# A change to a kernel

A Trainium2 kernel in raw Bass. Each change is traced through the code before it is run; then its result is given, and at the end why.

## The inputs

From the reference program:

~~~python
kernel_name = 'mk_xattn_ffn_d1_seqx_r4_0881f4'
~~~

The reference program's inputs, by name, type and shape:

~~~text
x: float32 [4, 512, 512]
ctx_512: float32 [4, 512, 128]
L0_xattn_Wq: float32 [128, 128]
L0_xattn_Wk: float32 [128, 128]
L0_xattn_gamma_raw: float32 []
L0_ffn_router_weight: float32 [16, 512]
L0_ffn_router_bias: float32 [16]
L0_ffn_gate_up_proj: float32 [16, 512, 1024]
L0_ffn_gate_up_proj_bias: float32 [16, 1024]
L0_ffn_down_proj: float32 [16, 512, 512]
L0_ffn_down_proj_bias: float32 [16, 512]
~~~

## The kernel

This version passes the check below. Parts that the changes do not touch are left out, as marked.

~~~python
import concourse.bass as bass
from concourse import mybir
from contextlib import ExitStack
P = 128
NB, N, H = 4, 512, 512
C = 128
HEADS = 4
E, TOP_K, D = 16, 4, 512
RT = N // P
NT = NB * RT
TOKENS = NB * N
HC = H // P
KEEP = max(1, int(N * 0.3))
SIM_SCALE = 1.0 / ((C // HEADS) ** 0.5 * HEADS)
ALPHA, LIMIT = 1.702, 7.0
# ... lines 16 to 20 left out
BIG = 2.0 ** 100
UNROLL = 4
# ... lines 23 to 30 stand in the diff
    AX = mybir.AxisListType
    x_v = x.rearrange("b (r p) h -> p (b r) h", p=P)
    ctx_v = ctx_in.rearrange("b (r p) c -> p (b r) c", p=P)
    out_v = out.rearrange("b n h -> (b n) h")
    gup_v = gup.rearrange("e (c p) d -> e p c d", p=P)
    dwn_v = dwn.rearrange("e (c p) h -> e p c h", p=P)
    xn_d = nc.dram_tensor("xn_rows", [TOKENS + P, H], fp32, kind="Internal").ap()
    acc_d = nc.dram_tensor("acc_rows", [TOKENS + P, H], fp32, kind="Internal").ap()
    slot_d = nc.dram_tensor("slot_rows", [SLOTS + P, 2], u32, kind="Internal").ap()
    ctx = ExitStack()
    with ctx:
        def sb(name, shape, dt=fp32):
            return ctx.enter_context(nc.sbuf_tensor(name, shape, dt))
        def sem(name):
            return ctx.enter_context(nc.semaphore(name))
        banks = [ctx.enter_context(nc.psum_tensor(f"bank{i}", [P, 512], fp32)) for i in range(2)]
        bank67 = [ctx.enter_context(nc.psum_tensor(f"bank{i}", [P, 512], fp32)) for i in range(2, 4)]
        psG = [ctx.enter_context(nc.psum_tensor(f"gate_up_ps{i}", [P, GU], fp32)) for i in range(2)]
# ... lines 49 to 51 left out
        ps_bd = psG[1][:, 0:512]
        ps_m = psG[1][:, 512:1024]
        ps_logit = ps_m[:, 0:RT * E]
        ps_rank = ps_m[:, 64:64 + RT * E]
        ps_rw = ps_m[:, 128:128 + HC * E]
        ps_ok = ps_m[:, 256:256 + RT]
# ... lines 58 to 63 stand in the diff
        wqT, wkT = sb("wqT", [P, C]), sb("wkT", [P, C])
        rw_sb = sb("rw_sb", [E, H])
# ... lines 66 to 80 stand in the diff
        sim = sb("sim", [P, 2, RT, N])
        work = sb("work", [P, N])
        marks = sb("marks", [P, N])
        junk = sb("junk", [P, RT, N], mybir.dt.bfloat16)
# ... lines 85 to 97 left out
        st1 = sb("st1", [P, 2, RT, 6])
        mv1 = sb("mv1", [P, 2, RT, 2])
# ... lines 100 to 106 stand in the diff
        st = sb("st", [P, RT, 6])
        mv = sb("mv", [P, RT, 2])
# ... lines 109 to 119 left out
        score = sb("score", [P, RT, TOP_K])
        hot = sb("hot", [P, RT, TOP_K, E])
        hotv = sb("hotv", [P, RT, TOP_K, E])
        onehot = sb("onehot", [P, RT, E])
        before = sb("before", [P, NT + 1, E])
        dense = sb("dense", [P, RT, E])
# ... lines 126 to 160 stand in the diff
                     "a_done", "at_ps", "x1_done", "var1", "sd1", "aff1", "base_done", "var2", "sd2", "aff2",
# ... lines 162 to 173 stand in the diff
            sp.dma_start(ctx_sb[:], ctx_v).then_inc(S["ctx_in_s"], 16)
            sp.dma_start(wq_sb[:], wq).then_inc(S["const_in"], 16)
            sp.dma_start(wk_sb[:], wk).then_inc(S["const_in"], 16)
            sp.dma_start(rw_sb[:], rw).then_inc(S["const_in"], 16)
            sp.dma_start(bd_sb[:], dwnb).then_inc(S["const_in"], 16)
            sp.dma_start(rb_sb[:], rb.rearrange("(a e) -> a e", a=1).broadcast_to([P, E])).then_inc(S["const_in"], 16)
            sp.dma_start(gam[:, 0:1], gamma_raw.rearrange("(a e) -> a e", a=1).broadcast_to([P, 1])).then_inc(S["const_in"], 16)
# ... lines 181 to 213 stand in the diff
        def _(pool):
            c = S["pool_c"]
            pool.memset(ident[:], 0.0).then_inc(c, 1)
# ... lines 217 to 219 left out
            pool.affine_select(out=ident[:], in_=ident[:], compare_op=ALU.not_equal, fill=1.0, base=0,
                               pattern=[[-1, P]], channel_multiplier=1).then_inc(c, 1)
            pool.affine_select(out=lower[:], in_=lower[:], compare_op=ALU.is_gt, fill=0.0, base=0,
                               pattern=[[1, P]], channel_multiplier=-1).then_inc(c, 1)
            kw = dict(allow_small_or_imprecise_dtypes=True)
# ... lines 225 to 234 stand in the diff
            n = [0]
            def link(ins):
                n[0] += 1
                ins.then_inc(S["pchain"], 1)
                pool.wait_ge(S["pchain"], n[0])
            scattered = [0]
            def scatter(batches, count):
                for k in range(scattered[0], min(scattered[0] + count, batches * RT * TOP_K)):
                    if k == 0:
                        pool.wait_ge(S["pad_out"], 48)
                    if k % (RT * TOP_K) == 0:
                        pool.wait_ge(S["payload_done"], k // (RT * TOP_K) + 1)
                    pool.indirect_dma_start(slot_d, bass.IndirectOffsetOnAxis(slot_i[:, k:k + 1], 0),
                                            payload[:, k, :], None).then_inc(S["scat"], 16)
                    scattered[0] += 1
            for b in range(NB):
                for it, gain in enumerate(GAINS):
                    for h in range(2):
                        rr = slice(2 * h, 2 * h + 2)
                        pool.wait_ge(S["counted"], RT * (len(GAINS) * b + it) + 2 * h + 2)
                        link(pool.tensor_scalar(step_u[:, h, 0:2], signs[:, b % 2, rr], float(N - 2 * AIM),
                                                -gain / 2, ALU.add, ALU.mult))
                        link(pool.tensor_tensor(step_u[:, h, 2:4], step_u[:, h, 0:2], slope[:, b % 2, rr], ALU.mult))
                        pool.tensor_tensor(nguess[:, b % 2, rr], nguess[:, b % 2, rr], step_u[:, h, 2:4],
# ... lines 259 to 305 stand in the diff
            def link(ins):
                n[0] += 1
                ins.then_inc(S["achain"], 1)
                act.wait_ge(S["achain"], n[0])
            act.wait_ge(S["const_in"], 96)
            nc.scalar.activation(gam[:, 1:2], gam[:, 0:1], ACT.Sigmoid).then_inc(S["gam_done"], 1)
            def front(b):
# ... lines 313 to 315 left out
                nc.scalar.copy(ctxT[:], ps_q[:]).then_inc(S["ctxT_done"], 1)
# ... lines 317 to 328 left out
            def search(b):
                act.wait_ge(S["var1"], b + 1)
                nc.scalar.activation(sd1[:], mv1[:, :, :, 1], ACT.Sqrt, bias=eps_c[:]).then_inc(S["sd1"], 1)
# ... lines 332 to 334 left out
                for it in range(len(GAINS)):
                    for r in range(RT):
                        if it and r % 2 == 0:
                            act.wait_ge(S["moved"], 2 * (len(GAINS) * b + it - 1) + r // 2 + 1)
                        nc.scalar.activation(junk[:, r, :], sim[:, b % 2, r, :], ACT.Sign, bias=nguess[:, b % 2, r:r + 1],
                                             accum_out=signs[:, b % 2, r:r + 1]).then_inc(S["counted"], 1)
            def gates(b):
# ... lines 342 to 352 stand in the diff
                nc.scalar.activation(sd[:], mv[:, :, 1], ACT.Sqrt, bias=eps_c[:]).then_inc(S["sd2"], 1)
                act.wait_ge(S["aff2"], b + 1)
                if b:
                    act.wait_ge(S["xn2_out"], 16 * b)
                    act.wait_ge(S["xt_ps"], RT * b)
                for r in range(RT):
                    nc.scalar.activation(xn2[:, r, :], x1[:, r, :], ACT.Identity,
                                         bias=b2[:, r:r + 1], scale=r2[:, r:r + 1]).then_inc(S["xn2_done"], 1)
# ... lines 361 to 375 left out
            for b in range(NB):
# ... lines 377 to 379 left out
                if b + 1 < NB:
                    gates(b + 1)
                if b + 2 < NB:
# ... lines 383 to 434 stand in the diff
            pe.wait_ge(S["pool_c"], 5)
            pe.wait_ge(S["const_in"], 96)
            T_(ps_k[:, 0:P], wq_sb[:], ident[:])
            T_(ps_k[:, P:2 * P], wk_sb[:], ident[:])
            for c in range(HC):
                last = T_(ps_rw[:, c * E:(c + 1) * E], rw_sb[:, c * P:(c + 1) * P], ident[0:E, 0:E])
            last.then_inc(S["wT_ps"], 1)
            pe.wait_ge(S["ctx_in_s"], 16)
            def front(b):
                if b:
                    pe.wait_ge(S["qk_done"], 2 * b)
                for r in range(RT):
                    last = T_(ps_q[:, r * P:(r + 1) * P], ctx_sb[:, b * RT + r, :], ident[:])
# ... lines 448 to 461 left out
            for b in range(NB):
# ... lines 463 to 469 left out
                for r in range(RT):
# ... lines 471 to 473 left out
                    for j in range(RT):
                        last = T_(ps_t[r % 2][:, j * P:(j + 1) * P], A[:, j, r * P:(r + 1) * P], ident[:])
                    last.then_inc(S["at_ps"], 1)
                pe.wait_ge(S["x1_done"], RT * (b + 1))
                for r in range(RT):
# ... lines 479 to 482 left out
                    for c in range(HC):
                        last = T_(ps_t[r % 2][:, c * P:(c + 1) * P], xn2[:, r, c * P:(c + 1) * P], ident[:])
# ... lines 485 to 488 left out
                for r in range(RT):
                    for c in range(HC):
                        last = nc.tensor.matmul(ps_logit[:, r * E:(r + 1) * E], xn2T[:, r, c * P:(c + 1) * P],
# ... lines 492 to 499 left out
                for r in range(RT):
                    last = T_(ps_scT[:, r * P:(r + 1) * P], dense[:, r, :], ident[:])
# ... lines 502 to 508 left out
                if b + 2 < NB:
                    front(b + 2)
            nc.tensor.matmul(ps_rank[:, 0:E], ones[:], before[:, NT, :], start=True, stop=True).then_inc(S["cnt_ps"], 1)
            pe.wait_ge(S["table_done"], 1)
# ... lines 513 to 573 stand in the diff
            V = nc.vector
            def link(ins):
                n[0] += 1
                ins.then_inc(S["chain"], 1)
                dve.wait_ge(S["chain"], n[0])
            def send(ins):
                n[0] += 1
# ... lines 581 to 592 stand in the diff
            dve.wait_ge(S["wT_ps"], 1)
            V.tensor_copy(wqT[:], ps_k[:, 0:P]).then_inc(S["wT_done"], 1)
# ... lines 595 to 657 left out
            for b in range(NB):
# ... lines 659 to 662 left out
                for r in range(RT):
                    V.scalar_tensor_tensor(out=A[:, r, :], in0=sim[:, b % 2, r, :], scalar=thr[:, r:r + 1],
                                           in1=A[:, r, :], op0=ALU.is_ge, op1=ALU.mult).then_inc(S["a_done"], 1)
# ... lines 666 to 673 stand in the diff
                    dve.wait_ge(S["acc_out"], 16 * b)
# ... lines 675 to 681 stand in the diff
                join()
                for r in range(RT):
                    ins = V.bn_aggr(mv[:, r, :], st[:, r, :])
                    if r < RT - 1:
                        send(ins)
# ... lines 687 to 706 left out
                for r in range(RT):
                    i = RT * b + r
                    ins = V.tensor_tensor(before[:, i + 1, :], before[:, i, :], onehot[:, r, :], ALU.add)
# ... lines 710 to 729 left out
                V.tensor_copy(payload[:, sl, 1].bitcast(fp32), score[:].rearrange("p r k -> p (r k)")).then_inc(S["payload_done"], 1)
                dve.wait_ge(S["xn2_done"], RT * (b + 1))
                for r in range(RT):
                    i = RT * b + r
                    dve.wait_ge(S["bd_ps"], i + 1)
# ... lines 735 to 798 stand in the diff
_OUTS = [((4, 512, 512), "float32")]
# ... lines 800 to 810 left out
    for i, (shape, dtype) in enumerate(_OUTS):
# ... lines 812 to 816 left out
~~~

## The check

Each version is built for the chip and then run in the instruction-level simulator with its race detector on. The run must end, and the outputs must be finite and agree with the reference within bounds. A version can fail by a data race, a semaphore race, a deadlock, NaN or inf, wrong values, a read of memory that it has not written, or a refusal by the build. The simulator fills memory that was never written with NaN and refuses most reads of bytes that still belong to an earlier tile.

## Change 1, to the kernel above

~~~diff
--- before.py
+++ after.py
@@ -23,8 +23,11 @@
 TILES = -(-(TOKENS * TOP_K // P + E - 1) // UNROLL) * UNROLL
 SLOTS = E * TOKENS
 GU = 2 * D
-TABLE = TILES + 2
+WIDE = GU + H
+TABLE = TILES + 4
+LAPS = TILES // UNROLL
 def xattn_moe_kernel(nc, x, ctx_in, wq, wk, gamma_raw, rw, rb, gup, gupb, dwn, dwnb, out):
+    f32r = mybir.dt.float32r
     fp32, u32, i32 = mybir.dt.float32, mybir.dt.uint32, mybir.dt.int32
     ALU = mybir.AluOpType
     ACT = mybir.ActivationFunctionType
@@ -58,6 +61,36 @@
         ps_scT = ps_t[0][0:E, :]
         ps_x, ps_h = banks
         ps_y = bank67
+        raw_w = sb("raw_w", [P, HC, WIDE])
+        raw_b = sb("raw_b", [P, HC, GU // HC])
+        bgu = sb("bgu", [P, 2, GU])
+        gslot = sb("gslot", [P, UNROLL, 2], u32)
+        aslot = sb("aslot", [P, UNROLL, 2], u32)
+        ident = sb("ident", [P, P])
+        tile_tab = sb("tile_tab", [1, 8, TABLE], i32)
+        laps_tab = sb("laps_tab", [1, 1], i32)
+        slot_i = sb("slot_i", [P, NT * TOP_K], u32)
+        payload = sb("payload", [P, NT * TOP_K, 2], u32)
+        at = -(-nc.sbuf_base // 64) * 64
+        half_bytes = 2 * HC * WIDE * 4
+        w = nc.alloc_sbuf_tensor_at("w", [P, 2, 2, HC, WIDE], f32r, offset=at)
+        even_half = sb("even_half", [P, half_bytes // 4 + 16])
+        free = [at + 2 * half_bytes]
+        def tile_sb(name, shape, dt=fp32):
+            n = 4
+            for d in shape[1:]:
+                n *= d
+            t = nc.alloc_sbuf_tensor_at(name, shape, dt, offset=free[0])
+            free[0] += -(-n // 64) * 64
+            return t
+        xg = tile_sb("xg", [P, UNROLL, H])
+        xh, xl = tile_sb("xh", [P, 2, H], f32r), tile_sb("xl", [P, 2, H], f32r)
+        gu = tile_sb("gu", [P, GU])
+        gc, uc = tile_sb("gc", [P, D]), tile_sb("uc", [P, D])
+        sg, h1 = tile_sb("sg", [P, D]), tile_sb("h1", [P, D])
+        hb = tile_sb("hb", [P, 2, D])
+        hh, hl = tile_sb("hh", [P, 2, D], f32r), tile_sb("hl", [P, 2, D], f32r)
+        yb = tile_sb("yb", [P, 2, H])
         x_sb = sb("x_sb", [P, NT, H])
         ctx_sb = sb("ctx_sb", [P, NT, C])
         wq_sb, wk_sb = sb("wq_sb", [P, C]), sb("wk_sb", [P, C])
@@ -66,15 +99,11 @@
         rwT = sb("rwT", [P, HC * E])
         rb_sb = sb("rb_sb", [P, E])
         bd_sb = sb("bd_sb", [E, H])
-        ident = sb("ident", [P, P])
         lower = sb("lower", [P, P])
         ones = sb("ones", [P, P])
         iota_e = sb("iota_e", [P, E])
         slot0_e = sb("slot0_e", [P, E])
         token_id = sb("token_id", [P, NT], i32)
-        pad_i = sb("pad_i", [P, (SLOTS + P) // P], i32)
-        pad_rows = sb("pad_rows", [P, (SLOTS + P) // P, 2], i32)
-        zero_rows = sb("zero_rows", [P, H])
         gam = sb("gam", [P, 4])
         eps_c = sb("eps_c", [P, 1])
         ctxT, qT, kT = sb("ctxT", [P, N]), sb("qT", [P, N]), sb("kT", [P, N])
@@ -100,7 +129,10 @@
         sd1 = sb("sd1", [P, 2, RT])
         thr = sb("thr", [P, RT])
         A = sb("A", [P, RT, N])
-        base = sb("base", [P, RT, N])
+        pads = (SLOTS + P) // P
+        pad_i = A[:, 0, 0:pads].bitcast(i32)
+        pad_rows = A[:].rearrange("p r n -> p (r n)")[:, N:N + 2 * pads].bitcast(i32).rearrange("p (a t) -> p a t", t=2)
+        zero_rows = A[:, 3, :]
         x1 = sb("x1", [P, RT, N])
         xn2 = sb("xn2", [P, RT, N])
         xn2T = sb("xn2T", [P, RT, N])
@@ -126,35 +158,19 @@
         denseT = sb("denseT", [E, RT * P])
         pos = sb("pos", [P, RT, E])
         posk = sb("posk", [P, RT, TOP_K])
-        slot_i = sb("slot_i", [P, NT * TOP_K], u32)
-        payload = sb("payload", [P, NT * TOP_K, 2], u32)
         base_out = x1
         cnt = sb("cnt", [1, E])
-        ncmp = sb("ncmp", [1, E, E])
         jtab = sb("jtab", [1, E])
         til = sb("til", [1, E])
         cum = sb("cum", [1, 2, E])
         ttab = sb("ttab", [1, TABLE])
         alt = sb("alt", [1, E])
-        cmp_t = sb("cmp_t", [1, TABLE, E])
-        cmp_w = sb("cmp_w", [1, TABLE, E])
-        tf = sb("tf", [1, 6, TABLE])
-        tile_tab = sb("tile_tab", [1, 4, TABLE], i32)
-        end_tab = sb("end_tab", [1, E], i32)
-        wgu = sb("wgu", [P, 2, HC, GU])
-        wdn = sb("wdn", [P, 2, HC, H])
-        bgu = sb("bgu", [P, 2, GU])
-        slot_sb = sb("slot_sb", [P, UNROLL, 2], u32)
-        xg = x_sb[:, 0:2, :]
-        xT = x_sb[:, 2:4, :]
-        gu = x_sb[:, 4:6, :].rearrange("p a h -> p (a h)")
-        gc = x_sb[:, 6, :]
-        uc = x_sb[:, 7, :]
-        sg = x_sb[:, 8, :]
-        h1 = x_sb[:, 9, :]
-        hb = x_sb[:, 10:12, :]
-        hT = x_sb[:, 12:14, :]
-        yb = x_sb[:, 14:16, :]
+        flat_a, flat_x = A[0:1].rearrange("p r n -> p (r n)"), xn2T[0:1].rearrange("p r n -> p (r n)")
+        cmp_t = flat_a[:, 0:TABLE * E].rearrange("p (t e) -> p t e", e=E)
+        tf = flat_a[:, TABLE * E:TABLE * (E + 8)].rearrange("p (w t) -> p w t", w=8)
+        cmp_w = flat_x[:, 0:TABLE * E].rearrange("p (t e) -> p t e", e=E)
+        ncmp = flat_x[:, TABLE * E:TABLE * E + E * E].rearrange("p (t e) -> p t e", e=E)
+        lapj = sb("lapj", [1, LAPS])
         S = {}
         for name in ("const_in", "ctx_in_s", "bias_in", "pad_out", "pool_c", "dve_c", "wT_ps", "wT_done", "gam_done",
                      "ctxT_ps", "ctxT_done", "q_ps", "k_ps", "qk_done", "s_ps", "s_done", "sig_done",
@@ -162,12 +178,23 @@
                      "xn2_done", "xn2_out", "xt_ps", "xt_done", "logit_ps", "dl_done", "ex_done", "hot_done",
                      "rank_ps", "dense_done", "scT_ps", "scT_done", "bd_ps", "bo_done", "acc_out", "slots_done",
                      "payload_done", "scat", "chain", "cnt_ps", "table_done", "guess_done", "counted", "moved", "ok_done", "ok_ps",
-                     "w0_in", "w1_in", "gathered0", "gathered1", "xT_ps", "xT_done", "gu_ps", "gu_read", "gc_done", "sg_done",
-                     "h_done", "hT_ps", "hT_done", "y_ps", "y_done", "added",
-                     "fin", "achain", "pchain", "turn"):
+                     "raw_in", "hi_done", "lo_done", "xT_ps", "xh_done", "xl_done", "gu_ps", "gu_read", "gc_done", "sg_done",
+                     "h_done", "hT_ps", "hh_done", "hl_done", "y_ps", "y_done", "added",
+                     "fin", "all_added", "achain", "pchain", "turn"):
             S[name] = sem(name)
         x_in = [sem(f"x_in{b}") for b in range(NB)]
-        slots_in = [sem(f"slots_in{k}") for k in range(UNROLL)]
+        gslot_in = [sem(f"gslot_in{k}") for k in range(UNROLL)]
+        aslot_in = [sem(f"aslot_in{k}") for k in range(UNROLL)]
+        gathered = [sem(f"gathered{k}") for k in range(UNROLL)]
+        def known(T, below=1):
+            return isinstance(T, int) and T < below
+        def entry(eng, row, T, lo, hi):
+            cell = tile_tab[0:1, row, T:T + 1] if isinstance(T, int) else tile_tab[0:1, row, bass.ds(T, 1)]
+            return eng.value_load(cell, min_val=lo, max_val=hi)
+        def final_lap(eng):
+            return eng.value_load(laps_tab[0:1, 0:1], min_val=TOKENS * TOP_K // P // UNROLL - 1, max_val=LAPS - 1)
+        def slot_count(T, k):
+            return 16 * ((T - k) // UNROLL + 1) if isinstance(T, int) else 4 * (T - k) + 16
         block = ctx.enter_context(nc.Block())
         @block.sync
         def _(sp):
@@ -181,33 +208,27 @@
             for b in range(NB):
                 sp.dma_start(x_sb[:, b * RT:(b + 1) * RT, :], x_v[:, b * RT:(b + 1) * RT, :]).then_inc(x_in[b], 16)
             sp.wait_ge(S["dve_c"], 3)
-            sp.dma_start(slot_d.rearrange("(p a) t -> p a t", p=P), pad_rows[:].bitcast(u32)).then_inc(S["pad_out"], 16)
-            sp.dma_start(xn_d[TOKENS:TOKENS + P, :], zero_rows[:]).then_inc(S["pad_out"], 16)
-            sp.dma_start(acc_d[TOKENS:TOKENS + P, :], zero_rows[:]).then_inc(S["pad_out"], 16)
-            def load_expert(e, par):
-                done = S["w1_in"] if par else S["w0_in"]
-                sp.dma_start(wgu[:, par], gup_v[e]).then_inc(done, 16)
-                sp.dma_start(wdn[:, par], dwn_v[e]).then_inc(done, 16)
-                sp.dma_start(bgu[:, par], gupb[e:e + 1, :].broadcast_to([P, GU])).then_inc(done, 16)
-            load_expert(0, 0)
-            load_expert(1, 1)
+            sp.dma_start(slot_d.rearrange("(p a) t -> p a t", p=P), pad_rows.bitcast(u32)).then_inc(S["pad_out"], 16)
+            sp.dma_start(xn_d[TOKENS:TOKENS + P, :], zero_rows).then_inc(S["pad_out"], 16)
+            sp.dma_start(acc_d[TOKENS:TOKENS + P, :], zero_rows).then_inc(S["pad_out"], 16)
+            def load_expert(e):
+                gate_up, down, bias = (gup_v[e], dwn_v[e], gupb[e:e + 1, :]) if isinstance(e, int) else (
+                    gup_v[bass.ds(e, 1)].rearrange("a p c d -> p (a c) d"),
+                    dwn_v[bass.ds(e, 1)].rearrange("a p c d -> p (a c) d"), gupb[bass.ds(e, 1), :])
+                sp.dma_start(raw_w[:, :, 0:GU], gate_up).then_inc(S["raw_in"], 16)
+                sp.dma_start(raw_w[:, :, GU:WIDE], down).then_inc(S["raw_in"], 16)
+                sp.dma_start(raw_b[:].rearrange("p c d -> p (c d)"), bias.broadcast_to([P, GU])).then_inc(S["raw_in"], 16)
+            load_expert(0)
             for b in range(NB):
                 rows = slice(b * N, (b + 1) * N)
                 sp.wait_ge(S["xn2_done"], RT * (b + 1))
                 sp.dma_start(xn_d[rows, :].rearrange("(r p) h -> p r h", p=P), xn2[:]).then_inc(S["xn2_out"], 16)
                 sp.wait_ge(S["bo_done"], RT * (b + 1))
                 sp.dma_start(acc_d[rows, :].rearrange("(r p) h -> p r h", p=P), base_out[:]).then_inc(S["acc_out"], 16)
-            sp.wait_ge(S["table_done"], 1)
-            with sp.Fori(1, E // 2) as i:
-                for par in range(2):
-                    end = sp.value_load(end_tab[0:1, bass.ds(2 * i + (par - 2), 1)], min_val=0, max_val=TILES)
-                    sp.wait_ge(S["y_ps"], end + 1)
-                    e = 2 * i + par
-                    done = S["w1_in"] if par else S["w0_in"]
-                    sp.dma_start(wgu[:, par], gup_v[bass.ds(e, 1)].rearrange("a p c d -> p (a c) d")).then_inc(done, 16)
-                    sp.dma_start(wdn[:, par], dwn_v[bass.ds(e, 1)].rearrange("a p c d -> p (a c) d")).then_inc(done, 16)
-                    sp.dma_start(bgu[:, par], gupb[bass.ds(e, 1), :].broadcast_to([P, GU])).then_inc(done, 16)
-            sp.wait_ge(S["added"], 16 * TILES)
+            with sp.Fori(1, E) as e:
+                sp.wait_ge(S["lo_done"], HC * e)
+                load_expert(e)
+            sp.wait_ge(S["all_added"], 1)
             sp.dma_start(out_v, acc_d[0:TOKENS, :]).then_inc(S["fin"], 16)
             sp.wait_ge(S["fin"], 16)
         @block.gpsimd
@@ -225,10 +246,11 @@
             pool.iota(iota_e[:], pattern=[[1, E]], base=0, channel_multiplier=0, **kw).then_inc(c, 1)
             pool.iota(slot0_e[:], pattern=[[TOKENS, E]], base=0, channel_multiplier=0, **kw).then_inc(c, 1)
             pool.iota(token_id[:], pattern=[[P, NT]], base=0, channel_multiplier=1).then_inc(c, 1)
-            pool.iota(pad_i[:], pattern=[[1, (SLOTS + P) // P]], base=0, channel_multiplier=1).then_inc(c, 1)
+            pool.iota(pad_i, pattern=[[1, (SLOTS + P) // P]], base=0, channel_multiplier=1).then_inc(c, 1)
             pool.iota(jtab[:], pattern=[[P, E]], base=0, channel_multiplier=0, **kw).then_inc(c, 1)
             pool.iota(ttab[:], pattern=[[1, TABLE]], base=0, channel_multiplier=0, **kw).then_inc(c, 1)
             pool.memset(alt[:], -1.0).then_inc(c, 1)
+            pool.iota(lapj[:], pattern=[[UNROLL, LAPS]], base=0, channel_multiplier=0, **kw).then_inc(c, 1)
             pool.iota(iota8[:], pattern=[[1, 8]], base=0, channel_multiplier=0, **kw).then_inc(c, 1)
             pool.wait_ge(c, 12)
             pool.memset(alt[:, 0:E:2], 1.0).then_inc(c, 1)
@@ -259,47 +281,52 @@
                                            ALU.add).then_inc(S["moved"], 1)
                         if b >= 2:
                             scatter(b - 1, 2)
+                pool.wait_ge(S["raw_in"], 48)
+                pool.tensor_copy(w[:, 0, 0, b, :], raw_w[:, b, :]).then_inc(S["hi_done"], 1)
+                pool.tensor_copy(bgu[:, 0, b * (GU // HC):(b + 1) * (GU // HC)], raw_b[:, b, :])
+                pool.wait_ge(S["hi_done"], b + 1)
+                pool.tensor_tensor(w[:, 0, 1, b, :], raw_w[:, b, :], w[:, 0, 0, b, :].bitcast(fp32),
+                                   ALU.subtract).then_inc(S["lo_done"], 1)
             scatter(NB, NT * TOP_K)
             pool.wait_ge(S["scat"], 16 * NT * TOP_K)
             pool.sem_inc(S["slots_done"], 1)
             pool.wait_ge(S["xn2_out"], 16 * NB)
             pool.wait_ge(S["acc_out"], 16 * NB)
             def gather(T, k):
-                gathered = S[f"gathered{k % 2}"]
-                pool.indirect_dma_start(xg[:, k % 2, :], None, xn_d,
-                                        bass.IndirectOffsetOnAxis(slot_sb[:, k, 0:1], 0)).then_inc(gathered, 16)
+                pool.wait_ge(gslot_in[k], slot_count(T, k))
+                if not known(T, UNROLL):
+                    pool.wait_ge(S["xT_ps"], T - UNROLL + 1)
+                pool.sem_inc(S["turn"], 1)
+                pool.indirect_dma_start(xg[:, k, :], None, xn_d,
+                                        bass.IndirectOffsetOnAxis(gslot[:, k, 0:1], 0)).then_inc(gathered[k], 16)
             def add(T, k):
-                pool.indirect_dma_start(acc_d, bass.IndirectOffsetOnAxis(slot_sb[:, k, 0:1], 0),
+                pool.wait_ge(S["y_done"], T + 1)
+                if not known(T):
+                    pool.wait_ge(S["added"], 16 * T)
+                pool.sem_inc(S["turn"], 1)
+                pool.indirect_dma_start(acc_d, bass.IndirectOffsetOnAxis(aslot[:, k, 0:1], 0),
                                         yb[:, k % 2, :], None, compute_op=ALU.add).then_inc(S["added"], 16)
-            def step(T, k, first=False, last=False):
-                nk, pk = (k + 1) % UNROLL, (k - 1) % UNROLL
-                if not last:
-                    pool.wait_ge(slots_in[nk], 16 * ((T + 1 - nk) // UNROLL + 1) if isinstance(T, int) else 4 * (T + 1 - nk) + 16)
-                    if not first:
-                        pool.wait_ge(S["xT_ps"], T)
-                    pool.sem_inc(S["turn"], 1)
-                    gather(T + 1, nk)
-                if not first:
-                    pool.wait_ge(S["y_done"], T)
-                    if not (isinstance(T, int) and T == 1):
-                        pool.wait_ge(S["added"], 16 * (T - 1))
-                    pool.sem_inc(S["turn"], 1)
-                    add(T - 1, pk)
-            pool.wait_ge(slots_in[0], 16)
+            def step(T, k):
+                gather(T + 2, (k + 2) % UNROLL)
+                if not known(T):
+                    add(T - 1, (k - 1) % UNROLL)
+            pool.wait_ge(S["table_done"], 1)
+            final = final_lap(pool)
             gather(0, 0)
+            gather(1, 1)
             for T in range(UNROLL):
-                step(T, T, first=(T == 0))
-            with pool.Fori(1, TILES // UNROLL) as lap:
-                for k in range(UNROLL - 1):
+                step(T, T)
+            with pool.Fori(1, final + 1) as lap:
+                for k in range(UNROLL):
                     step(UNROLL * lap + k, k)
-                k = UNROLL - 1
-                T = UNROLL * lap + k
-                step(T, k)
-            pool.wait_ge(S["y_done"], TILES)
-            pool.wait_ge(S["added"], 16 * (TILES - 1))
-            add(TILES - 1, UNROLL - 1)
-            pool.wait_ge(S["gathered0"], 16 * (TILES // 2 + 1))
-            pool.wait_ge(slots_in[1], 16 * (TILES // UNROLL + 1))
+            add(UNROLL * final + (UNROLL - 1), UNROLL - 1)
+            pool.wait_ge(S["added"], 16 * UNROLL * final + 16 * UNROLL)
+            pool.sem_inc(S["all_added"], 1)
+            for k in range(2):
+                pool.wait_ge(gathered[k], 16 * final + 32)
+                pool.wait_ge(aslot_in[k], 16 * final + 32)
+            pool.wait_ge(gslot_in[2], 16 * final + 32)
+            pool.sem_inc(S["turn"], 1)
         @block.scalar
         def _(act):
             n = [0]
@@ -342,11 +369,13 @@
                 if b:
                     act.wait_ge(S["x1_done"], RT * b)
                     act.wait_ge(S["at_ps"], RT * b)
+                else:
+                    act.wait_ge(S["pad_out"], 48)
                 for r in range(RT):
                     nc.scalar.activation(A[:, r, :], sim[:, b % 2, r, :], ACT.Sigmoid, scale=SIM_SCALE).then_inc(S["sig_done"], 1)
                 act.wait_ge(S["aff1"], b + 1)
                 for r in range(RT):
-                    nc.scalar.activation(base[:, r, :], x_sb[:, RT * b + r, :], ACT.Identity,
+                    nc.scalar.activation(x_sb[:, RT * b + r, :], x_sb[:, RT * b + r, :], ACT.Identity,
                                          bias=b1[:, r:r + 1], scale=s1[:, r:r + 1]).then_inc(S["base_done"], 1)
             def norm(b):
                 act.wait_ge(S["var2"], b + 1)
@@ -383,52 +412,70 @@
                     front(b + 2)
             act.wait_ge(S["table_done"], 1)
             act.wait_ge(S["slots_done"], 1)
-            def load_slots(T, k):
-                off = act.value_load(tile_tab[0:1, 0, T:T + 1] if isinstance(T, int) else tile_tab[0:1, 0, bass.ds(T, 1)],
-                                     min_val=0, max_val=SLOTS)
-                act.dma_start(slot_sb[:, k, :], slot_d[bass.ds(off, P), :]).then_inc(slots_in[k], 16)
-            def copy_xT(T, k):
+            act.wait_ge(S["acc_out"], 16 * NB)
+            act.wait_ge(S["xn2_out"], 16 * NB)
+            act.wait_ge(S["cnt_ps"], 1)
+            def load_slots(T, k, buf, done, off=None):
+                off = entry(act, 0, T, 0, SLOTS) if off is None else off
+                act.dma_start(buf[:, k, :], slot_d[bass.ds(off, P), :]).then_inc(done[k], 16)
+            def high_x(T, k):
                 act.wait_ge(S["xT_ps"], T + 1)
-                if not (isinstance(T, int) and T < 2):
+                if not known(T, 2):
                     act.wait_ge(S["gu_ps"], T - 1)
-                nc.scalar.copy(xT[:, k % 2, :], ps_x[:]).then_inc(S["xT_done"], 1)
+                nc.scalar.copy(xh[:, k % 2, :], ps_x[:]).then_inc(S["xh_done"], 1)
+            def high_h(T, k):
+                act.wait_ge(S["hT_ps"], T + 1)
+                if not known(T, 2):
+                    act.wait_ge(S["y_ps"], T)
+                nc.scalar.copy(hh[:, k % 2, :], ps_h[:]).then_inc(S["hh_done"], 1)
             def sigmoid(T, k):
                 act.wait_ge(S["gc_done"], T + 1)
-                if not (isinstance(T, int) and T == 0):
+                if not known(T):
                     act.wait_ge(S["h_done"], T)
-                nc.scalar.activation(sg, gc, ACT.Sigmoid, scale=ALPHA).then_inc(S["sg_done"], 1)
-            def copy_hT(T, k):
-                act.wait_ge(S["hT_ps"], T + 1)
-                if not (isinstance(T, int) and T < 2):
-                    act.wait_ge(S["y_ps"], T)
-                nc.scalar.copy(hT[:, k % 2, :], ps_h[:]).then_inc(S["hT_done"], 1)
+                nc.scalar.activation(sg[:], gc[:], ACT.Sigmoid, scale=ALPHA).then_inc(S["sg_done"], 1)
             def scale_y(T, k):
+                act.wait_ge(aslot_in[k], slot_count(T, k))
                 act.wait_ge(S["y_ps"], T + 2)
-                if not (isinstance(T, int) and T < 2):
+                if not known(T, 2):
                     act.wait_ge(S["added"], 16 * (T - 1))
                 nc.scalar.mul(yb[:, k % 2, :], ps_y[k % 2][:],
-                              slot_sb[:, k, 1:2].bitcast(fp32)).then_inc(S["y_done"], 1)
+                              aslot[:, k, 1:2].bitcast(fp32)).then_inc(S["y_done"], 1)
+            def split_high(T, k):
+                some, first, end = entry(act, 5, T, 0, 1), entry(act, 3, T, 0, HC - 1), entry(act, 4, T, 0, HC)
+                buf, got = entry(act, 6, T, 0, 1), entry(act, 7, T, 1, 48 * E)
+                with act.If(some):
+                    with act.Fori(first, end) as c:
+                        act.wait_ge(S["raw_in"], got)
+                        if not known(T):
+                            act.wait_ge(S["y_ps"], T + 1)
+                        nc.scalar.copy(w[:, bass.ds(buf, 1), 0, bass.ds(c, 1), :].rearrange("p a c d -> p (a c d)"),
+                                       raw_w[:, bass.ds(c, 1), :].rearrange("p c d -> p (c d)")).then_inc(S["hi_done"], 1)
             def step(T, k):
-                know = isinstance(T, int)
-                if not (know and T == 0):
-                    copy_hT(T - 1, (k - 1) % UNROLL)
-                copy_xT(T + 1, (k + 1) % UNROLL)
+                load_slots(T + 3, (k + 3) % UNROLL, gslot, gslot_in)
+                off = entry(act, 0, T + 2, 0, SLOTS)
+                if not known(T):
+                    high_h(T - 1, (k - 1) % UNROLL)
+                high_x(T + 1, (k + 1) % UNROLL)
                 sigmoid(T, k)
-                if not (know and T < 2):
+                if not known(T):
+                    scale_y(T - 1, (k - 1) % UNROLL)
+                if not known(T, 2):
                     act.wait_ge(S["added"], 16 * (T - 1))
-                load_slots(T + 2, (k + 2) % UNROLL)
-                if not (know and T == 0):
-                    scale_y(T - 1, (k - 1) % UNROLL)
-            load_slots(0, 0)
-            load_slots(1, 1)
-            copy_xT(0, 0)
+                load_slots(T + 2, (k + 2) % UNROLL, aslot, aslot_in, off)
+                split_high(T, k)
+            final = final_lap(act)
+            for T in range(3):
+                load_slots(T, T, gslot, gslot_in)
+            for T in range(2):
+                load_slots(T, T, aslot, aslot_in)
+            high_x(0, 0)
             for T in range(UNROLL):
                 step(T, T)
-            with act.Fori(1, TILES // UNROLL) as lap:
+            with act.Fori(1, final + 1) as lap:
                 for k in range(UNROLL):
                     step(UNROLL * lap + k, k)
-            copy_hT(TILES - 1, UNROLL - 1)
-            scale_y(TILES - 1, UNROLL - 1)
+            high_h(UNROLL * final + (UNROLL - 1), UNROLL - 1)
+            scale_y(UNROLL * final + (UNROLL - 1), UNROLL - 1)
         @block.tensor
         def _(pe):
             T_ = nc.tensor.transpose
@@ -513,61 +560,64 @@
             pe.sem_inc(S["y_ps"], 1)
             pe.wait_ge(S["bo_done"], NT)
             def tr_x(T, k):
-                pe.wait_ge(S[f"gathered{k % 2}"], 8 * (T - k % 2) + 16)
-                if not (isinstance(T, int) and T == 0):
-                    pe.wait_ge(S["xT_done"], T)
+                pe.wait_ge(gathered[k], slot_count(T, k))
+                if not known(T):
+                    pe.wait_ge(S["xl_done"], T)
                 for c in range(HC):
-                    last = T_(ps_x[:, c * P:(c + 1) * P], xg[:, k % 2, c * P:(c + 1) * P], ident[:])
+                    last = T_(ps_x[:, c * P:(c + 1) * P], xg[:, k, c * P:(c + 1) * P], ident[:])
                 last.then_inc(S["xT_ps"], 1)
             def tr_h(T, k):
                 pe.wait_ge(S["h_done"], T + 1)
-                if not (isinstance(T, int) and T == 0):
-                    pe.wait_ge(S["hT_done"], T)
+                if not known(T):
+                    pe.wait_ge(S["hl_done"], T)
                 for c in range(HC):
                     last = T_(ps_h[:, c * P:(c + 1) * P], hb[:, k % 2, c * P:(c + 1) * P], ident[:])
                 last.then_inc(S["hT_ps"], 1)
-            def tab(row, T, hi):
-                return pe.value_load(tile_tab[0:1, row, T:T + 1] if isinstance(T, int) else tile_tab[0:1, row, bass.ds(T, 1)],
-                                     min_val=0, max_val=hi)
+            def product(out_ps, high, low, buf, cols):
+                n_mm = 3 * HC
+                m = 0
+                for c in range(HC):
+                    rows = slice(c * P, (c + 1) * P)
+                    for lhs, part in ((high, 0), (high, 1), (low, 0)):
+                        last = nc.tensor.matmul(out_ps, lhs[:, rows],
+                                                w[:, bass.ds(buf, 1), part, c, cols].rearrange("p a d -> p (a d)"),
+                                                start=(m == 0), stop=(m == n_mm - 1))
+                        m += 1
+                return last
             def gate_up(T, k, half, buf):
-                for c in range(HC):
-                    last = nc.tensor.matmul(psG[k % 2][:, half * 512:(half + 1) * 512], xT[:, k % 2, c * P:(c + 1) * P],
-                                            wgu[:, bass.ds(buf, 1), c, half * 512:(half + 1) * 512].rearrange("p a d -> p (a d)"),
-                                            start=(c == 0), stop=(c == HC - 1))
+                cols = slice(half * 512, (half + 1) * 512)
+                last = product(psG[k % 2][:, cols], xh[:, k % 2, :], xl[:, k % 2, :], buf, cols)
                 if half:
                     last.then_inc(S["gu_ps"], 1)
             def down(T, k, buf):
-                pe.wait_ge(S["hT_done"], T + 1)
-                if not (isinstance(T, int) and T < 2):
+                pe.wait_ge(S["hl_done"], T + 1)
+                if not known(T, 2):
                     pe.wait_ge(S["y_done"], T - 1)
-                for c in range(HC):
-                    last = nc.tensor.matmul(ps_y[k % 2][:], hT[:, k % 2, c * P:(c + 1) * P],
-                                            wdn[:, bass.ds(buf, 1), c, :].rearrange("p a d -> p (a d)"),
-                                            start=(c == 0), stop=(c == HC - 1))
-                last.then_inc(S["y_ps"], 1)
+                product(ps_y[k % 2][:], hh[:, k % 2, :], hl[:, k % 2, :], buf, slice(GU, WIDE)).then_inc(S["y_ps"], 1)
             def step(T, k):
-                know = isinstance(T, int)
-                buf, even, odd = tab(1, T, 1), tab(2, T, 48 * 8), tab(3, T, 48 * 8)
-                pe.wait_ge(S["w0_in"], even)
-                pe.wait_ge(S["w1_in"], odd)
-                pe.wait_ge(S["xT_done"], T + 1)
-                if not (know and T < 2):
+                buf, need = entry(pe, 1, T, 0, 1), entry(pe, 2, T, HC, HC * E)
+                pe.wait_ge(S["lo_done"], need)
+                pe.wait_ge(S["xl_done"], T + 1)
+                if not known(T, 2):
                     pe.wait_ge(S["gu_read"], T - 1)
                 gate_up(T, k, 0, buf)
-                if not (know and T == 0):
+                if not known(T):
                     tr_h(T - 1, (k - 1) % UNROLL)
                 tr_x(T + 1, (k + 1) % UNROLL)
                 gate_up(T, k, 1, buf)
-                if not (know and T == 0):
-                    down(T - 1, (k - 1) % UNROLL, tab(1, T - 1, 1))
+                if not known(T):
+                    down(T - 1, (k - 1) % UNROLL, entry(pe, 1, T - 1, 0, 1))
+            final = final_lap(pe)
             tr_x(0, 0)
             for T in range(UNROLL):
                 step(T, T)
-            with pe.Fori(1, TILES // UNROLL) as lap:
+            with pe.Fori(1, final + 1) as lap:
                 for k in range(UNROLL):
                     step(UNROLL * lap + k, k)
-            tr_h(TILES - 1, UNROLL - 1)
-            down(TILES - 1, UNROLL - 1, tab(1, TILES - 1, 1))
+            last_tile = UNROLL * final + (UNROLL - 1)
+            buf = entry(pe, 1, last_tile, 0, 1)
+            tr_h(last_tile, UNROLL - 1)
+            down(last_tile, UNROLL - 1, buf)
         @block.vector
         def _(dve):
             n = [0]
@@ -581,12 +631,12 @@
                 ins.then_inc(S["chain"], 1)
             def join():
                 dve.wait_ge(S["chain"], n[0])
-            dve.wait_ge(S["pool_c"], 14)
-            link(V.memset(pad_rows[:], 0))
+            dve.wait_ge(S["pool_c"], 15)
+            link(V.memset(pad_rows, 0))
             link(V.memset(minus_big[:], -BIG))
-            V.memset(zero_rows[:], 0.0).then_inc(S["dve_c"], 1)
+            V.memset(zero_rows, 0.0).then_inc(S["dve_c"], 1)
             V.memset(eps_c[:], EPS).then_inc(S["dve_c"], 1)
-            V.tensor_scalar(pad_rows[:, :, 0], pad_i[:], P - 1, TOKENS, ALU.bitwise_and, ALU.bitwise_or).then_inc(S["dve_c"], 1)
+            V.tensor_scalar(pad_rows[:, :, 0], pad_i, P - 1, TOKENS, ALU.bitwise_and, ALU.bitwise_or).then_inc(S["dve_c"], 1)
             V.memset(before[:, 0, :], 0.0).then_inc(S["dve_c"], 1)
             V.tensor_copy(payload[:, :, 0].rearrange("p (i k) -> p i k", k=TOP_K),
                           token_id[:].bitcast(u32).unsqueeze(2).broadcast_to([P, NT, TOP_K])).then_inc(S["dve_c"], 1)
@@ -666,8 +716,8 @@
                 dve.wait_ge(S["a_done"], RT * (b + 1))
                 dve.wait_ge(S["base_done"], RT * (b + 1))
                 for r in range(RT):
-                    send(V.scalar_tensor_tensor(out=base[:, r, :], in0=A[:, r, :], scalar=gam[:, 2:3],
-                                                in1=base[:, r, :], op0=ALU.mult, op1=ALU.add))
+                    send(V.scalar_tensor_tensor(out=x_sb[:, RT * b + r, :], in0=A[:, r, :], scalar=gam[:, 2:3],
+                                                in1=x_sb[:, RT * b + r, :], op0=ALU.mult, op1=ALU.add))
                 join()
                 if b:
                     dve.wait_ge(S["xn2_done"], RT * b)
@@ -675,7 +725,7 @@
                 for r in range(RT):
                     dve.wait_ge(S["at_ps"], RT * b + r + 1)
                     V.scalar_tensor_tensor(out=x1[:, r, :], in0=ps_t[r % 2], scalar=gam[:, 2:3],
-                                           in1=base[:, r, :], op0=ALU.mult, op1=ALU.add).then_inc(S["x1_done"], 1)
+                                           in1=x_sb[:, RT * b + r, :], op0=ALU.mult, op1=ALU.add).then_inc(S["x1_done"], 1)
                 dve.wait_ge(S["x1_done"], RT * (b + 1))
                 for r in range(RT):
                     send(V.bn_stats(st[:, r, :], x1[:, r, :]))
@@ -735,64 +785,111 @@
                     V.tensor_tensor(base_out[:, r, :], ps_bd, x1[:, r, :], ALU.add).then_inc(S["bo_done"], 1)
             dve.wait_ge(S["cnt_ps"], 1)
             link(V.tensor_copy(cnt[:], ps_rank[0:1, 0:E]))
-            link(V.tensor_tensor(ncmp[:], cnt[:].unsqueeze(2).broadcast_to([1, E, E]),
+            link(V.tensor_tensor(ncmp, cnt[:].unsqueeze(2).broadcast_to([1, E, E]),
                                  jtab[:].unsqueeze(1).broadcast_to([1, E, E]), ALU.is_gt))
-            link(V.tensor_reduce(til[:], ncmp[:], AX.X, ALU.add))
+            link(V.tensor_reduce(til[:], ncmp, AX.X, ALU.add))
+            link(V.tensor_scalar(til[:], til[:], 1.0, None, ALU.max))
             link(V.tensor_copy(cum[:, 0, :], til[:]))
             src = 0
             for s in (1, 2, 4, 8):
                 link(V.tensor_tensor(cum[:, 1 - src, s:E], cum[:, src, s:E], cum[:, src, 0:E - s], ALU.add))
                 link(V.tensor_copy(cum[:, 1 - src, 0:s], cum[:, src, 0:s]))
                 src = 1 - src
-            link(V.tensor_copy(end_tab[:], cum[:, src, :]))
-            link(V.tensor_tensor(cmp_t[:], ttab[:].unsqueeze(2).broadcast_to([1, TABLE, E]),
+            link(V.tensor_scalar(lapj[:], lapj[:], cum[:, src, E - 1:E], None, ALU.is_lt))
+            link(V.tensor_reduce(tf[:, 0, 0:1], lapj[:], AX.X, ALU.add))
+            link(V.tensor_scalar(laps_tab[:], tf[:, 0, 0:1], -1.0, None, ALU.add))
+            link(V.tensor_tensor(cmp_t, ttab[:].unsqueeze(2).broadcast_to([1, TABLE, E]),
                                  cum[:, src, :].unsqueeze(1).broadcast_to([1, TABLE, E]), ALU.is_ge))
-            link(V.tensor_reduce(tf[:, 0, :], cmp_t[:], AX.X, ALU.add))
-            link(V.tensor_tensor(cmp_w[:], cmp_t[:], til[:].unsqueeze(1).broadcast_to([1, TABLE, E]), ALU.mult))
-            link(V.tensor_reduce(tf[:, 1, :], cmp_w[:], AX.X, ALU.add))
-            link(V.tensor_tensor(cmp_w[:], cmp_t[:], alt[:].unsqueeze(1).broadcast_to([1, TABLE, E]), ALU.mult))
-            link(V.tensor_reduce(tf[:, 2, :], cmp_w[:], AX.X, ALU.add))
+            link(V.tensor_reduce(tf[:, 0, :], cmp_t, AX.X, ALU.add))
+            link(V.tensor_tensor(cmp_w, cmp_t, til[:].unsqueeze(1).broadcast_to([1, TABLE, E]), ALU.mult))
+            link(V.tensor_reduce(tf[:, 1, :], cmp_w, AX.X, ALU.add))
+            link(V.tensor_tensor(cmp_w, cmp_t, alt[:].unsqueeze(1).broadcast_to([1, TABLE, E]), ALU.mult))
+            link(V.tensor_reduce(tf[:, 2, :], cmp_w, AX.X, ALU.add))
             link(V.tensor_tensor(tf[:, 3, :], ttab[:], tf[:, 1, :], ALU.subtract))
             link(V.tensor_scalar(tf[:, 3, :], tf[:, 3, :], float(P), None, ALU.mult))
             link(V.scalar_tensor_tensor(out=tf[:, 3, :], in0=tf[:, 0, :], scalar=float(TOKENS), in1=tf[:, 3, :],
                                         op0=ALU.mult, op1=ALU.add))
             link(V.tensor_scalar(tf[:, 3, :], tf[:, 3, :], float(SLOTS), None, ALU.min))
-            link(V.tensor_scalar(tf[:, 0, :], tf[:, 0, :], float(E - 1), None, ALU.min))
-            link(V.tensor_tensor(tf[:, 4, :], tf[:, 0, :], tf[:, 2, :], ALU.subtract))
-            link(V.tensor_scalar(tf[:, 4, :], tf[:, 4, :], 2.0, 24.0, ALU.add, ALU.mult))
-            link(V.tensor_scalar(tf[:, 4, :], tf[:, 4, :], float(48 * E // 2), None, ALU.min))
-            link(V.tensor_tensor(tf[:, 5, :], tf[:, 0, :], tf[:, 2, :], ALU.add))
-            link(V.tensor_scalar(tf[:, 5, :], tf[:, 5, :], 24.0, 48.0, ALU.mult, ALU.max))
-            link(V.tensor_copy(tile_tab[:, 0, :], tf[:, 3, :]))
-            link(V.tensor_copy(tile_tab[:, 1, :], tf[:, 2, :]))
-            link(V.tensor_copy(tile_tab[:, 2, :], tf[:, 4, :]))
-            V.tensor_copy(tile_tab[:, 3, :], tf[:, 5, :]).then_inc(S["table_done"], 1)
+            tabs = lambda row: tf[:, row, 0:TABLE - 1]
+            link(V.tensor_tensor(tabs(4), tf[:, 0, 1:TABLE], tabs(0), ALU.subtract))
+            link(V.tensor_scalar(tabs(4), tabs(4), float(HC), None, ALU.mult))
+            link(V.tensor_tensor(tabs(5), ttab[:, 0:TABLE - 1], tabs(1), ALU.subtract))
+            link(V.tensor_scalar(tabs(6), tabs(5), 1.0, float(HC), ALU.add, ALU.min))
+            link(V.tensor_tensor(tabs(6), tabs(6), tabs(4), ALU.max))
+            link(V.tensor_scalar(tabs(5), tabs(5), float(HC), None, ALU.min))
+            link(V.tensor_tensor(tabs(7), tabs(6), tabs(5), ALU.is_gt))
+            link(V.tensor_scalar(tabs(4), tabs(0), float(E - 1), None, ALU.is_lt))
+            link(V.tensor_tensor(tabs(7), tabs(7), tabs(4), ALU.mult))
+            link(V.tensor_scalar(tabs(5), tabs(5), float(HC - 1), None, ALU.min))
+            ints = lambda row: tile_tab[:, row, 0:TABLE - 1]
+            link(V.tensor_copy(ints(0), tabs(3)))
+            link(V.tensor_copy(ints(1), tabs(2)))
+            link(V.tensor_scalar(tabs(0), tabs(0), float(E - 1), None, ALU.min))
+            link(V.tensor_scalar(ints(2), tabs(0), 1.0, float(HC), ALU.add, ALU.mult))
+            link(V.tensor_copy(ints(3), tabs(5)))
+            link(V.tensor_copy(ints(4), tabs(6)))
+            link(V.tensor_copy(ints(5), tabs(7)))
+            link(V.tensor_scalar(ints(6), tabs(2), -1.0, 1.0, ALU.mult, ALU.add))
+            link(V.tensor_scalar(tabs(0), tabs(0), 2.0, 48.0, ALU.add, ALU.mult))
+            V.tensor_scalar(ints(7), tabs(0), float(48 * E), None, ALU.min).then_inc(S["table_done"], 1)
             dve.wait_ge(S["table_done"], 1)
+            dve.wait_ge(S["slots_done"], 1)
+            dve.wait_ge(S["acc_out"], 16 * NB)
+            dve.wait_ge(S["xn2_out"], 16 * NB)
             c0 = n[0]
-            def step(T, k):
-                know = isinstance(T, int)
-                buf = dve.value_load(tile_tab[0:1, 1, T:T + 1] if know else tile_tab[0:1, 1, bass.ds(T, 1)],
-                                     min_val=0, max_val=1)
+            def low_x(T, k):
+                dve.wait_ge(S["xh_done"], T + 1)
+                V.tensor_tensor(xl[:, k % 2, :], ps_x[:], xh[:, k % 2, :].bitcast(fp32),
+                                ALU.subtract).then_inc(S["xl_done"], 1)
+            def low_h(T, k):
+                dve.wait_ge(S["hh_done"], T + 1)
+                V.tensor_tensor(hl[:, k % 2, :], ps_h[:], hh[:, k % 2, :].bitcast(fp32),
+                                ALU.subtract).then_inc(S["hl_done"], 1)
+            def gate(T, k, buf):
                 dve.wait_ge(S["gu_ps"], T + 1)
-                V.tensor_tensor(gu, psG[k % 2][:], bgu[:, bass.ds(buf, 1), :].rearrange("p a d -> p (a d)"),
+                V.tensor_tensor(gu[:], psG[k % 2][:], bgu[:, bass.ds(buf, 1), :].rearrange("p a d -> p (a d)"),
                                 ALU.add).then_inc(S["gu_read"], 1)
                 dve.wait_ge(S["gu_read"], T + 1)
-                gv = gu.rearrange("p (d t) -> p t d", t=2)
-                V.tensor_scalar(gc, gv[:, 0, :], LIMIT, None, ALU.min).then_inc(S["gc_done"], 1)
-                V.tensor_scalar(uc, gv[:, 1, :], LIMIT, -LIMIT, ALU.min, ALU.max).then_inc(S["chain"], 1)
+                gv = gu[:].rearrange("p (d t) -> p t d", t=2)
+                V.tensor_scalar(gc[:], gv[:, 0, :], LIMIT, None, ALU.min).then_inc(S["gc_done"], 1)
+                V.tensor_scalar(uc[:], gv[:, 1, :], LIMIT, -LIMIT, ALU.min, ALU.max).then_inc(S["chain"], 1)
                 dve.wait_ge(S["chain"], 2 * T + (c0 + 1))
                 dve.wait_ge(S["gc_done"], T + 1)
-                V.scalar_tensor_tensor(out=h1, in0=uc, scalar=1.0, in1=gc, op0=ALU.add, op1=ALU.mult).then_inc(S["chain"], 1)
+                V.scalar_tensor_tensor(out=h1[:], in0=uc[:], scalar=1.0, in1=gc[:], op0=ALU.add,
+                                       op1=ALU.mult).then_inc(S["chain"], 1)
                 dve.wait_ge(S["chain"], 2 * T + (c0 + 2))
                 dve.wait_ge(S["sg_done"], T + 1)
-                if not (know and T < 2):
+                if not known(T, 2):
                     dve.wait_ge(S["hT_ps"], T - 1)
-                V.tensor_tensor(hb[:, k % 2, :], h1, sg, ALU.mult).then_inc(S["h_done"], 1)
+                V.tensor_tensor(hb[:, k % 2, :], h1[:], sg[:], ALU.mult).then_inc(S["h_done"], 1)
+            def split_low(T, k):
+                some, first, end = entry(dve, 5, T, 0, 1), entry(dve, 3, T, 0, HC - 1), entry(dve, 4, T, 0, HC)
+                nbuf, need = entry(dve, 6, T, 0, 1), entry(dve, 2, T, HC, HC * E)
+                with dve.If(some):
+                    with dve.Fori(first, end) as c:
+                        dve.wait_ge(S["hi_done"], need + c + 1)
+                        bcols = bgu[:].rearrange("p a (c d) -> p a c d", c=HC)
+                        V.tensor_copy(bcols[:, bass.ds(nbuf, 1), bass.ds(c, 1), :].rearrange("p a c d -> p (a c d)"),
+                                      raw_b[:, bass.ds(c, 1), :].rearrange("p c d -> p (c d)"))
+                        V.tensor_tensor(w[:, bass.ds(nbuf, 1), 1, bass.ds(c, 1), :].rearrange("p a c d -> p (a c d)"),
+                                        raw_w[:, bass.ds(c, 1), :].rearrange("p c d -> p (c d)"),
+                                        w[:, bass.ds(nbuf, 1), 0, bass.ds(c, 1), :].rearrange("p a c d -> p (a c d)").bitcast(fp32),
+                                        ALU.subtract).then_inc(S["lo_done"], 1)
+            def step(T, k):
+                buf = entry(dve, 1, T, 0, 1)
+                if not known(T):
+                    low_h(T - 1, (k - 1) % UNROLL)
+                low_x(T + 1, (k + 1) % UNROLL)
+                gate(T, k, buf)
+                split_low(T, k)
+            final = final_lap(dve)
+            low_x(0, 0)
             for T in range(UNROLL):
                 step(T, T)
-            with dve.Fori(1, TILES // UNROLL) as lap:
+            with dve.Fori(1, final + 1) as lap:
                 for k in range(UNROLL):
                     step(UNROLL * lap + k, k)
+            low_h(UNROLL * final + (UNROLL - 1), UNROLL - 1)
 _INS = ["x", "ctx_512", "L0_xattn_Wq", "L0_xattn_Wk", "L0_xattn_gamma_raw", "L0_ffn_router_weight",
         "L0_ffn_router_bias", "L0_ffn_gate_up_proj", "L0_ffn_gate_up_proj_bias", "L0_ffn_down_proj",
         "L0_ffn_down_proj_bias"]
~~~

### Trace

**1. Hunks, in order.**
- Constants: WIDE=1536, TABLE=84, LAPS=20, `f32r`.
- SBUF: `raw_w`, `raw_b`, `bgu`, `gslot`, `aslot`, `ident` and the tables move first. `w` is placed at `at`, `even_half` reserves its first half, and `tile_sb` places tiles after `w`.
- `pad_*`, `zero_rows` become views of `A`; `base` goes; table scratch goes into `A` and `xn2T`.
- Semaphores: `w0_in`, `w1_in` and `slots_in` give way to `raw_in`, `hi_done`, `lo_done`, `gslot_in`, `aslot_in`, four `gathered`, `all_added`.
- SP loads one expert at a time. Pool splits expert 0 and its gather runs two ahead. ACT and DVE split later experts. PE does three products per chunk. Loops end at `final`. The DVE table is rebuilt.

**2. Overlay extents.** half_bytes = 2·4·1536·4 = 49152. `even_half` holds 49152+64 bytes from the old base, so w[:,0] lies inside the reservation. w[:,1] lies on x_sb (32768), ctx_sb (8192) and the small constants. The tiles total 8192+8192+4096+8192+4096+8192+4096 = 45056 bytes, over sim, junk, A and probably part of x1. Is anything there live in the tile phase? That phase reads ident, tile_tab, laps_tab, raw_*, bgu, gslot and aslot, all allocated before `at`. None is covered.

**3. First writes into the overlay.** ACT waits `table_done`, `slots_done`, `acc_out`, `xn2_out`, `cnt_ps`; DVE and Pool wait equivalents. x1 as DMA source is covered by `acc_out` 64, xn2 by `xn2_out` 64, `ones` and `before` by `cnt_ps`, the DVE scratch in A by `table_done`. Pool's scatter reads of payload are not overlaid. Ordered.

**4. Pad views in A.** pads = 257. pad_i takes words 0–256, pad_rows 512–1025, zero_rows 1536–2047: disjoint. The first new writer of A is gates(0), which now has `act.wait_ge(S["pad_out"], 48)`. Three DMAs of 16 make 48, so all reads have landed.

**5. pool_c.** The lapj iota raises the final total from 14 to 15, and DVE now waits 15. `pool.wait_ge(c, 12)` still means the first alt memset is done, because lapj and iota8 come after it as 13 and 14. alt's second memset is number 15.

**6. x_sb in place.** ACT writes x_sb[b] after `aff1`, which comes after the statistics on that batch. DVE waits `base_done`, updates, joins, then reads it for x1. No printed line reads the original x later. The statistics lines are left out.

**7. Scratch sizes.** cmp_t has 84·16 = 1344 words; tf ends at 84·24 = 2016 ≤ 2048. cmp_w plus ncmp ends at 1600. DVE waits `cnt_ps` before writing, and PE's logit matmuls reading xn2T precede that matmul in PE order. Clear.

**8. Table values.** TILES = 80. `til` is at least 1, so the total lies in 64..79, laps in 16..20, and final in 15..19, inside value_load's bounds. Rows 0..82 are written; the highest read is load_slots(T+3) with T=79, which is 82. Tiles past the total have e=16: offset clamps to 32768 (the pad slots), `some`=0, need=64. Finite work on pad rows with weight 0.

**9. Split schedule.** Take expert e with five tiles: j=0..3 do chunk j; at j=4 first is 4 (clamped to 3 afterwards), end is 4, and `some` was computed as 4>4 = 0. With one tile: e(T+1)−e(T)=1 gives end=4, so chunks 0..3. With two tiles: [0,1) then [1,4). Each chunk is done once. e=15 is suppressed by `is_lt` 15.

**10. raw_w and its counters.** Expert 0: raw_in 48; Pool makes hi 1..4 and lo 1..4. SP's e=1 waits lo 4, loads, raw_in 96. ACT at expert 0 waits `got` = 48·2 = 96. DVE waits need+c+1 = 5 for c=0, which is ACT's first. The last load, e=15, waits lo 60. Could a reload overtake a reader? hi precedes lo for every chunk, and raw_b copies precede the lo increment on the same engine. No.

**11. Overwriting w[nbuf].** ACT waits `y_ps` ≥ T+1. The initial `pe.sem_inc(S["y_ps"], 1)` makes tile T−1 give T+1, so down(T−1), the previous expert's last reader, is finished. PE takes the new buffer only after `lo_done` need, 8 for expert 1. bgu is read after gu_ps, hence after that too.

**12. Slot and gather buffers.** gslot for T+3 replaces tile T−1's; ACT's high_x(T−1) had waited tr_x(T−1), which waited that gather. aslot for T+2 replaces T−2's after added 16(T−1). xg is reused after xT_ps T−3. Each semaphore gets its next DMA only after the previous count was met. `added` has one DMA at a time through `pool.wait_ge(S["added"], 16 * T)`.

**13. Other buffers.** xh for T+1 waits gu_ps T, tile T−1 done. hh for T−1 waits y_ps T−1, which is down(T−3). ps_x is rewritten only after xl_done, which follows ACT's read, so no bank is shared in time. ps_h is the same with hl_done. yb waits add(T−2).

**14. Cycle hunt, middle trip T.** PE step T needs lo from split_low(T−1), which needs split_high(T−1), which needs down(T−2) in PE step T−1 and add(T−3) from Pool step T−2. That add needs scale_y(T−3) in ACT step T−2. DVE low_x(T) needs tr_x(T), before gate_up's second half in PE step T−1. Pool gather(T+2) needs gslot from ACT step T−1. Every edge points back. For T=0 the waits are skipped and loads 0..2 precede.

**15. Last trip, final=15.** Last tile 63. Gathers reach 65: k=0,1 get 17 each, 16·15+32 = 272, as waited. gslot reaches 66, so k=2 gets 272. The adds total 64·16 = 1024, then `all_added` releases SP. tr_x, high_x and low_x all reach tile 64, with counts agreeing.

**16. Legality and numbers.** Each DVE subtract has at most one PSUM input; Pool touches SBUF only. Each product keeps start on m=0 and stop on m=11 in one bank: 512 columns. Operands are f32r on both sides, written as f32r by ACT, DVE or Pool. hi·hi + hi·lo + lo·hi keeps near fp32 accuracy; the Trainium skill does not state f32r's rounding.

**17. Space.** Added roughly 80.7 KB against 77.4 KB removed, growth about 3.3 KB. The printed tensors total about 204 KiB against the ≈208 KiB that the Trainium skill's SBUF page calls usable. Lines 85–97 and 109–119 are left out, so the exact total cannot be formed; this remains a small risk of refusal.

**18. Weighing.** No printed line gives a fault. The riskiest access is ACT's write to w[nbuf] over x_sb and, later, over a live expert; `act.wait_ge(S["y_ps"], T + 1)` and ACT's waits before the tile phase close it. The forecast is a pass, with an unseen space shortfall as the main doubt.

Verdict before the run: it passes the check (chance of passing: 75 in 100).

### Result

The version passed the check.

## Why change 1 passed

A near version failed with a data race:

~~~text
RaceCondition: Single-core race (core 0)
READ(laps_tab) without proper synchronization with prior op WRITE(laps_tab) which is DVE instruction #428, but this READ is only synchronized with DVE instructions through #412.
Prior Instruction I-5833 : DVE TensorScalarPtr wait:S[chain]>=331 out=[dt.int32@laps_tab_set:[[1, 1], [1, 1]]] in=[dt.float32@A_set+1344:[[2048, 1], [1, 1]], -1] op0=AluOpType.add reverse0=False op1=AluOpType.bypass reverse1=False apply_transpose=False is_tensor_scalar_addr=False is_scalar_tensor_tensor=False is_tensor_tensor_scan=False negate_second_output=False  update:S[chain]++1
[cut]
~~~

From that version to this one:

~~~diff
--- before.py
+++ after.py
@@ -311,4 +311,5 @@
                 if not known(T):
                     add(T - 1, (k - 1) % UNROLL)
+            pool.wait_ge(S["table_done"], 1)
             final = final_lap(pool)
             gather(0, 0)
~~~

The place that could most easily break is Pool's new read of `laps_tab`. DVE writes it with `link(V.tensor_scalar(laps_tab[:], tf[:, 0, 0:1], -1.0, None, ALU.add))`, and Pool reads it in `final = final_lap(pool)`. Pool's earlier waits, on `scat`, `xn2_out` and `acc_out`, reach back only to DVE work done before the table; likely `acc_out`, behind `bo_done`, is what reaches DVE #412. `slots_done` does not help, since Pool raises it itself.

The near version differs only by lacking `pool.wait_ge(S["table_done"], 1)`. Its message names DVE #428 as the write to `laps_tab`, with input at `A_set+1344`. That is `tf`, which starts after 84·16 = 1344 words, so the instruction is the quoted one. In this version the wait closes the pair: DVE raises `table_done` on its last table instruction, and each earlier linked one has completed by then.

The gathers themselves would have been held, because `gslot_in` is raised by DMAs that ACT starts after its own `table_done` wait. Only the direct register load was bare. The deciding rule comes from the message and the code: a reader on another engine needs a wait that covers the writing instruction.

On a chip. No chip run of this version is shown, and a pass in the simulator leaves that open.

The trace in hindsight. The forecast was right. Step 3 comes nearest to deciding it: "DVE and Pool wait equivalents" counts Pool's `table_done`, but for the overlay. No step asked who writes `laps_tab` before Pool loads it; step 2 checks only its address.

Step 14 is false in "Every edge points back": DVE's `low_x(T + 1)` in step T waits ACT's `high_x(T + 1)` of the same step, which waits PE's `tr_x(T + 1)` of that step. The order within the step keeps these free of a cycle.

Recounted and right: 45056 tile bytes, 1344 and 2016 words, 272, 1024, 80.7 against 77.4 KB. Steps 6 and 17 leaned on left-out lines; the pass settles the space doubt of step 17 for the build.

To carry over. When a loop bound moves from a constant to a table value loaded by several engines, check on each of them for a wait covering the table's writer before the load; waits on that writer's earlier work, or waits that come only after the load, do not cover it.
